# A change to a kernel

A Trainium2 kernel in Tile. Each change is traced through the code before it is run; then its result is given, and at the end why.

## The inputs

From the reference program:

~~~python
kernel_name = 'mk_adj_ffn_d1_adj_512_3b07e3'
def setup_inputs(seed: int = 0):
    np.random.seed(seed)
    _w = jnp.asarray
    def _rec_inputs():
        import jax
        import jax.numpy as jnp
        _gk = jax.random.key(seed)
        x = -0.0005207 + 1.001 * jax.random.normal(jax.random.fold_in(_gk, 1), (4096, 512), jnp.float32)
        _w = (1.0 + jnp.arange(4096, dtype=jnp.float32)) ** -0.5
        _w = _w / _w.mean()
        _pij = jnp.clip(0.00390625 * _w[:, None] * _w[None, :], 0.0, 1.0)
        _a = jax.random.uniform(jax.random.fold_in(_gk, 2), (4096, 4096)) < _pij
        _af = _a.astype(jnp.float32)
        adj = _af
        return x, adj
    x, adj = _rec_inputs()
    def _L0_gnn_setup():
        import jax, jax.numpy as jnp
        import numpy as np
        N = 4096
        INPUT_DIM = 512
        KEY_DIM = 64
        OUT_DIM = 512
        N_HEADS = 8
        IDENTITY_BIAS = 0.01
        MASK_VAL = 1e+16
        def _xavier(key, shape, gain=np.sqrt(2.0)):
            std = gain * np.sqrt(2.0 / (shape[-2] + shape[-1]))
            return jax.random.normal(key, shape, dtype=jnp.float32) * np.float32(std)
        key = jax.random.key(seed)
        kx, ka, kk, kq, kv, ko = jax.random.split(key, 6)
        node_matrix = jax.random.normal(kx, (N, INPUT_DIM), dtype=jnp.float32)
        adjacency_matrix = jax.random.bernoulli(ka, 0.01, (N, N)).astype(jnp.float32)
        Wks = _xavier(kk, (N_HEADS, INPUT_DIM, KEY_DIM))
        Wqs = _xavier(kq, (N_HEADS, INPUT_DIM, KEY_DIM))
        Wvs = _xavier(kv, (N_HEADS, INPUT_DIM, KEY_DIM))
        Wo = _xavier(ko, (N_HEADS, KEY_DIM, OUT_DIM))
        return {'node_matrix': node_matrix, 'adjacency_matrix': adjacency_matrix, 'Wks': Wks, 'Wqs': Wqs, 'Wvs': Wvs, 'Wo': Wo}
    _L0_gnn_all = _L0_gnn_setup()
    _L0_gnn_in = {k: v for k, v in _L0_gnn_all.items() if k in ('Wks', 'Wqs', 'Wvs', 'Wo', )}
    del _L0_gnn_all
    def _L0_ffn_setup():
        import jax, jax.numpy as jnp
        import numpy as np
        B, T, D = (4, 2048, 512)
        E, H, K = (8, 512, 2)
        key = jax.random.key(seed)
        ks = jax.random.split(key, 8)
        s_in = 1.0 / np.sqrt(D)
        s_h = 1.0 / np.sqrt(H)
        return {'x': jax.random.normal(ks[0], (B, T, D), dtype=jnp.float32), 'Wg': jax.random.uniform(ks[1], (D, E), jnp.float32, -s_in, s_in), 'bg': jax.random.uniform(ks[2], (E,), jnp.float32, -s_in, s_in), 'W1': jax.random.uniform(ks[3], (E, D, H), jnp.float32, -s_in, s_in), 'b1': jax.random.uniform(ks[4], (E, H), jnp.float32, -s_in, s_in), 'W2': jax.random.uniform(ks[5], (E, H, H), jnp.float32, -s_h, s_h), 'b2': jax.random.uniform(ks[6], (E, H), jnp.float32, -s_h, s_h)}
    _L0_ffn_all = _L0_ffn_setup()
    _L0_ffn_in = {k: v for k, v in _L0_ffn_all.items() if k in ('Wg', 'bg', 'W1', 'b1', 'W2', 'b2', )}
    del _L0_ffn_all
    return {
        "x": x,
        "adj": adj,
        "L0_gnn_Wks": _L0_gnn_in["Wks"],
        "L0_gnn_Wqs": _L0_gnn_in["Wqs"],
        "L0_gnn_Wvs": _L0_gnn_in["Wvs"],
        "L0_gnn_Wo": _L0_gnn_in["Wo"],
        "L0_ffn_Wg": _L0_ffn_in["Wg"],
        "L0_ffn_bg": _L0_ffn_in["bg"],
        "L0_ffn_W1": _L0_ffn_in["W1"],
        "L0_ffn_b1": _L0_ffn_in["b1"],
        "L0_ffn_W2": _L0_ffn_in["W2"],
        "L0_ffn_b2": _L0_ffn_in["b2"],
    }
~~~

## The kernel

This version passes the check below. Parts that the changes do not touch are left out, as marked.

~~~python
from contextlib import ExitStack
import concourse.bass as bass
import concourse.tile as tile
from concourse import mybir
from concourse.bass import ts
from concourse.masks import make_identity
from concourse._compat import with_exitstack
F32 = mybir.dt.float32
BF16 = mybir.dt.bfloat16
I32 = mybir.dt.int32
U16 = mybir.dt.uint16
AF = mybir.ActivationFunctionType
ALU = mybir.AluOpType
AX = mybir.AxisListType
PSUM = bass.MemoryType.PSUM
DRAM = bass.MemoryType.DRAM
P = 128
# ... lines 18 to 21 left out
ROOM = [
# ... lines 23 to 29 left out
def kernel_body(
# ... lines 31 to 33 left out
    adj: bass.AP,
# ... lines 35 to 41 left out
    b1: bass.AP,
# ... lines 43 to 45 left out
):
    nc = tc.nc
    dram = ctx.enter_context(tc.tile_pool(name="dram", bufs=1, space=DRAM))
    flag_d = dram.tile([1, 1], I32, name="flag_d")
    fast(tc, dram, flag_d, x, adj, Wks, Wqs, Wvs, Wo, Wg, bg, W1, b1, W2, b2, out)
    with tc.tile_pool(name="flag", bufs=1) as fp:
        flag = fp.tile([1, 1], I32, name="flag")
        nc.sync.dma_start(out=flag, in_=flag_d)
        bad = nc.values_load(
            flag[:, 0:1], min_val=0, max_val=1,
            skip_runtime_bounds_check_because="a sum of comparisons, at most 1",
        )
    with tc.If(bad > 0):
        general(tc, x, adj, Wks, Wqs, Wvs, Wo, Wg, bg, W1, b1, W2, b2, out)
def fast(tc, dram, flag_d, x, adj, Wks, Wqs, Wvs, Wo, Wg, bg, W1, b1, W2, b2, out):
    with ExitStack() as ctx:
        _fast(ctx, tc, dram, flag_d, x, adj, Wks, Wqs, Wvs, Wo, Wg, bg, W1, b1, W2, b2, out)
def _fast(ctx, tc, dram, flag_d, x, adj, Wks, Wqs, Wvs, Wo, Wg, bg, W1, b1, W2, b2, out):
    nc = tc.nc
    N, D = x.shape
    H, _, KD = Wks.shape
    E, _, HID = W1.shape
    DC = D // P
    HC = HID // P
    NT = N // P
    TB = 512
    TPB = TB // P
    NP = H * KD // P
# ... lines 74 to 80 stand in the diff
    R = N + P
    NB = (2 * N + E * (P - 1)) // P
    W = D + 4
    ctx.enter_context(tc.manual_schedule())
    kv_d = dram.tile([N + 1, KVW], I32, name="kv_d")
    q_d = dram.tile([P, NP, N], F32, name="q_d")
    xs_d = dram.tile([E * R + P, W], F32, name="xs_d")
    const = ctx.enter_context(tc.tile_pool(name="const", bufs=1))
    ident = const.tile([P, P], F32, name="ident")
    make_identity(nc, ident)
    eye = const.tile([P, P], F32, name="eye")
    nc.vector.tensor_scalar_mul(eye, ident, float(EYE_EXTRA))
    eps = const.tile([P, 1], F32, name="eps")
    nc.vector.memset(eps, EPS)
    bits = const.tile([P, NW, 16], U16, name="bits")
# ... lines 96 to 99 left out
    nc.gpsimd.affine_select(
        out=below, in_=below, pattern=[[1, P]], compare_op=ALU.is_gt, fill=0.0,
# ... lines 102 to 105 left out
    own_words = const.tile([P, NT, NW], U16, name="own_words")
    idx = []
    for i in range(NT):
        idx.append(const.tile([P, sum(ROOM[i])], I32, name=f"idx{i}"))
    over = const.tile([P, NT], F32, name="over")
    sums = const.tile([P, NT, H], F32, name="sums")
    wg = const.tile([P, DC, E], F32, name="wg")
    bg_sb = const.tile([P, E], F32, name="bg_sb")
    count = const.tile([P, E], BF16, name="count")
    nc.vector.memset(count, 0.0)
    start_e = const.tile([P, E], F32, name="start_e")
    nc.gpsimd.iota(start_e, pattern=[[R, E]], base=0, channel_multiplier=0,
                   allow_small_or_imprecise_dtypes=True)
    before = const.tile([P, E, E], F32, name="before")
    nc.vector.memset(before, 0.0)
    for e in range(1, E):
        nc.vector.memset(before[:, e, :e], 1.0)
    blank = const.tile([P, W], F32, name="blank")
# ... lines 124 to 168 stand in the diff
        cls = lp.tile([P, GL, 3, NT], BF16, tag="cls", name=f"cls_{g}")
        nc.vector.tensor_mul(cls[:, :, 1], ind[:, :, 0], ind[:, :, 1])
        nc.vector.tensor_sub(cls[:, :, 0], ind[:, :, 0], cls[:, :, 1])
        nc.vector.tensor_sub(cls[:, :, 2], ind[:, :, 1], cls[:, :, 1])
        C = GL * 3 * NT
        pre = psp.tile([P, GL, 3, NT], F32, tag=ptag, name=f"pre_{g}")
        tot = psp.tile([P, GL, 3, NT], F32, tag=ptag, name=f"tot_{g}")
        flat = cls.rearrange("p t c b -> p (t c b)")
        nc.tensor.matmul(tot.rearrange("p t c b -> p (t c b)"), ones, flat, start=True, stop=True)
        nc.tensor.matmul(pre.rearrange("p t c b -> p (t c b)"), below, flat, start=True, stop=True)
        scan = lp.tile([P, GL, 3, NT], F32, tag="scan", name=f"scan_{g}")
        nc.vector.tensor_tensor_scan(
            scan.rearrange("p t c b -> p (t c b)"), keep, tot.rearrange("p t c b -> p (t c b)"),
            initial=0.0, op0=ALU.mult, op1=ALU.add,
        )
        num = lp.tile([P, GL, 3], F32, tag="num", name=f"num_{g}")
        nc.vector.tensor_copy(num, scan[:, :, :, NT - 1])
        nc.vector.tensor_sub(scan, scan, tot)
        rank = lp.tile([P, GL, 3, NT], F32, tag="rank", name=f"rank_{g}")
        nc.vector.tensor_add(rank, scan, pre)
        room = rooms[g]
        spill = lp.tile([P, GL, 2], F32, tag="spill", name=f"spill_{g}")
        nc.vector.tensor_sub(spill, num[:, :, 0:3:2], room[:, :, 0:3:2])
        nc.vector.tensor_scalar_max(spill, spill, 0.0)
        need = lp.tile([P, GL, 2], F32, tag="need", name=f"need_{g}")
        nc.vector.tensor_add(need[:, :, 0], num[:, :, 1], spill[:, :, 0])
        nc.vector.tensor_add(need[:, :, 1], need[:, :, 0], spill[:, :, 1])
        nc.vector.tensor_tensor(
            over[:, t0 : t0 + GL], need[:, :, 1], room[:, :, 1], op=ALU.is_gt
        )
        shift = lp.tile([P, GL, 2], F32, tag="shift", name=f"shift_{g}")
# ... lines 200 to 202 left out
        base = lp.tile([P, GL], F32, tag="base", name=f"base_{g}")
        nc.vector.tensor_add(base, room[:, :, 0], room[:, :, 1])
        place = lp.tile([P, GL, NT], F32, tag="place", name=f"place_{g}")
        part = lp.tile([P, GL, NT], F32, tag="part", name=f"part_{g}")
        past = lp.tile([P, GL, NT], F32, tag="past", name=f"past_{g}")
        def wide(a):
            return a.unsqueeze(2).to_broadcast(F)
# ... lines 210 to 216 left out
            nc.vector.tensor_scalar_sub(past, past, BIG)
            dst = place if c == 0 else part
            nc.vector.tensor_mul(dst, past, cls[:, :, c])
        nc.vector.tensor_add(place, place, part)
        nc.vector.tensor_add(past, rank[:, :, 1], wide(room[:, :, 0]))
        nc.vector.tensor_scalar_sub(past, past, BIG)
        nc.vector.tensor_mul(past, past, cls[:, :, 1])
        nc.vector.tensor_add(place, place, past)
        whole = lp.tile([P, GL, NT], I32, tag="whole", name=f"whole_{g}")
        nc.vector.tensor_scalar_add(whole, place, BIG)
        low = lp.tile([P, GL, NT], I32, tag="low", name=f"low_{g}")
        nc.vector.tensor_single_scalar(low, whole, P - 1, op=ALU.bitwise_and)
# ... lines 229 to 235 stand in the diff
            slot_p[t0 + t], slot_s[t0 + t] = sp[:, t], ss[:, t]
    slot_p = [None] * NT
# ... lines 238 to 244 stand in the diff
        nc.gpsimd.iota(iota_s, pattern=[[1, 32]], base=0, channel_multiplier=0,
                       allow_small_or_imprecise_dtypes=True)
        key1 = lists_pool.tile([P, 1], F32, name="key1")
# ... lines 248 to 255 stand in the diff
        rooms = []
        for g in range(NT // GL):
            rm = lp.tile([P, GL, 3], F32, name=f"room{g}")
            for t in range(GL):
                for c in range(3):
                    nc.gpsimd.memset(rm[:, t, c : c + 1], float(P * ROOM[g * GL + t][c]))
            rooms.append(rm)
        wp = s1.enter_context(tc.tile_pool(name="wqkv", bufs=1))
        adjp = s1.enter_context(tc.tile_pool(name="adj", bufs=4))
        work = s1.enter_context(tc.tile_pool(name="p1", bufs=2))
        block = s1.enter_context(tc.tile_pool(name="p1b", bufs=1))
        ps_t = s1.enter_context(tc.tile_pool(name="ps1t", bufs=1, space=PSUM))
        ps_m = s1.enter_context(tc.tile_pool(name="ps1m", bufs=3, space=PSUM))
        ps_w = s1.enter_context(tc.tile_pool(name="ps1w", bufs=2, space=PSUM))
        ps_l = s1.enter_context(tc.tile_pool(name="ps1l", bufs=2, space=PSUM))
        words = wp.tile([P, NT, NT, NW], U16, name="words")
        wpat = wp.tile([P, P], F32, name="wpat")
# ... lines 273 to 283 stand in the diff
        zero = wp.tile([1, KVW], I32, name="zero")
        nc.gpsimd.memset(zero, 0)
        nc.gpsimd.dma_start(out=kv_d[0:1, :], in_=zero)
        xts, ats, xns = {}, {}, {}
# ... lines 288 to 298 stand in the diff
        for n, src in (("k", Wks), ("v", Wvs), ("q", Wqs)):
            w[n] = wp.tile([P, DC, H, KD], F32, name=f"w{n}")
            for c in range(DC):
                nc.scalar.dma_start(
                    out=w[n][:, c], in_=src[:, ts(c, P), :].rearrange("h p k -> p h k")
                )
            w[n] = w[n].rearrange("p c h k -> p c (h k)")
        load_x(1)
        load_a(0)
        load_a(1)
        xTs = {}
        def norm(i):
            xt = xts.pop(i)
            stats = work.tile([P, nc.vector.BN_STATS_DIM], F32, tag="stats", name=f"st_{i}")
            nc.vector.bn_stats(stats, xt)
            mv = work.tile([P, nc.vector.BN_AGGR_DIM], F32, tag="mv", name=f"mv_{i}")
            nc.vector.bn_aggr(mv, stats)
            rstd = work.tile([P, 1], F32, tag="rstd", name=f"rstd_{i}")
            nc.scalar.activation(rstd, mv[:, 1:2], AF.Sqrt, bias=eps)
            nc.vector.reciprocal(rstd, rstd)
            xns[i] = work.tile([P, D], F32, tag="xn", name=f"xn_{i}")
            nc.vector.tensor_scalar(
                xns[i], xt, mv[:, 0:1], rstd, op0=ALU.subtract, op1=ALU.mult
            )
        def turn_x(i):
            b, t = divmod(i, TPB)
            xn = xns.pop(i)
            pt = ps_t.tile([P, DC, P], F32, tag="pt", name=f"pt_{i}")
            for c in range(DC):
                nc.tensor.transpose(pt[:, c, :], xn[:, ts(c, P)], ident)
            if t == 0:
# ... lines 330 to 377 stand in the diff
        for i in range(NT):
# ... lines 379 to 385 stand in the diff
                nc.scalar.dma_start(out=wg, in_=Wg.rearrange("(c p) e -> p c e", p=P))
                nc.scalar.dma_start(out=bg_sb, in_=bg.partition_broadcast(P))
                nc.scalar.dma_start(out=xs_d[E * R : E * R + P, :], in_=blank)
# ... lines 389 to 398 stand in the diff
            for c in range(DC):
                nc.tensor.matmul(
                    pk, xT[:, c, ts(t, P)], w["k"][:, c, :], start=(c == 0), stop=(c == DC - 1)
                )
            for c in range(DC):
# ... lines 404 to 416 stand in the diff
                    pq = ps_m.tile([P, TB], F32, tag="mm", name=f"pq_{b}_{p}")
                    for c in range(DC):
                        nc.tensor.matmul(
                            pq, w["q"][:, c, ts(p, P)], xT[:, c, :],
                            start=(c == 0), stop=(c == DC - 1),
# ... lines 422 to 428 stand in the diff
    xs_ = {}
    scatters = []
    with ExitStack() as s2:
        ps_m = s2.enter_context(tc.tile_pool(name="ps_m", bufs=2, space=PSUM))
        ps_o = s2.enter_context(tc.tile_pool(name="ps_o", bufs=2, space=PSUM))
        small = s2.enter_context(tc.tile_pool(name="small", bufs=2, side="right"))
        mid = s2.enter_context(tc.tile_pool(name="mid", bufs=1, side="right"))
        s3 = ExitStack()
        ps_s = s3.enter_context(tc.tile_pool(name="ps_s", bufs=3, space=PSUM))
        ps_k = s3.enter_context(tc.tile_pool(name="ps_k", bufs=1, space=PSUM))
        kvp = s3.enter_context(tc.tile_pool(name="kvp", bufs=9))
        step = s3.enter_context(tc.tile_pool(name="step", bufs=3))
        qp = s3.enter_context(tc.tile_pool(name="qp", bufs=1))
# ... lines 442 to 447 left out
        for i in range(NT):
            ta, tm, tb = ROOM[i]
# ... lines 450 to 452 left out
            while a_ or b_:
                if a_:
                    order.append(a_.pop(0))
                if b_:
                    order.append(b_.pop(0))
            for k, (kind, at) in enumerate(order):
                s = len(steps)
                steps.append(dict(i=i, kind=kind, at=at, k=k, last=k == len(order) - 1))
                for u in range(2 if kind in ("own", "mid") else 1):
                    units.append((s, u))
        first_unit, last_unit = {}, {}
        for n, (s, u) in enumerate(units):
# ... lines 465 to 467 left out
        for s, st in enumerate(steps):
# ... lines 469 to 473 left out
        for n, (s, u) in enumerate(units):
            unit_at.setdefault(s, n)
        later = {}
        def at(n, job):
            later.setdefault(n, []).append(job)
        def gather(s):
            st = steps[s]
            g = kvp.tile([P, KVW], I32, tag="kv", name=f"kv_{s}")
            i = st["i"]
            if st["kind"] == "own":
                nc.sync.dma_start(
                    out=g[:, : 2 * HD], in_=kv_d[1 + i * P : 1 + (i + 1) * P, : 2 * HD]
                )
            else:
                nc.gpsimd.indirect_dma_start(
                    out=g, out_offset=None, in_=kv_d,
                    in_offset=bass.IndirectOffsetOnAxis(
                        ap=idx[i][:, st["at"] : st["at"] + 1], axis=0
# ... lines 492 to 494 left out
            st["wv"] = g[:, 2 * HD :].bitcast(U16)
        def load_q(i):
            q = qzs[i % NQB]
            nc.sync.dma_start(out=q[:KD, :, 0], in_=q_d[:KD, :, ts(i, P)])
            nc.sync.dma_start(out=q[KD:, :, 1], in_=q_d[KD:, :, ts(i, P)])
            xs_[i] = mid.tile([P, W], F32, tag="x", bufs=8, name=f"x_{i}")
            nc.sync.dma_start(out=xs_[i][:, :D], in_=x[ts(i, P), :])
        def turn(s):
            st = steps[s]
            g, i = st["kv"], st["i"]
            pk = ps_k.tile([P, NP, P], F32, tag="k", name=f"pkT_{s}")
            for p in range(NP):
                nc.tensor.transpose(pk[:, p, :], g[:, ts(p, P)], ident)
            kT = step.tile([P, NP, P], F32, tag="kT", name=f"kT_{s}")
            nc.scalar.copy(kT, pk)
            st["kT"] = kT
            if st["kind"] == "own":
                wv, bv = own_words[:, i, :], bits
            else:
                wv = st["wv"][:, i * NW : (i + 1) * NW]
                bv = bits
                if st["kind"] == "a":
                    wv, bv = wv[:, : NW // 2], bits[:, : NW // 2]
                elif st["kind"] == "b":
                    wv, bv = wv[:, NW // 2 :], bits[:, NW // 2 :]
            nw = bv.shape[1]
            t = step.tile([P, NW, 16], U16, tag="t", bufs=4, name=f"t_{s}")
            nc.vector.tensor_tensor(
                t[:, :nw], wv.unsqueeze(2).to_broadcast([P, nw, 16]), bv, op=ALU.bitwise_and
            )
            st["t"] = t[:, :nw].rearrange("p w k -> p (w k)")
            if st["kind"] == "own":
                m = step.tile([P, P], F32, tag="m", bufs=2, name=f"m_{s}")
                nc.vector.scalar_tensor_tensor(
                    m, st["t"], 0.0, eye, op0=ALU.is_gt, op1=ALU.add
# ... lines 530 to 532 left out
        def scores(n):
# ... lines 534 to 537 left out
            ps = ps_s.tile([P, HD], F32, tag="s", name=f"ps_{n}")
            full = kind in ("own", "mid")
            if full:
                for k in range(2):
                    p = 2 * u + k
                    nc.tensor.matmul(
                        ps[:, k * 2 * P : (k + 1) * 2 * P], st["kT"][:, p, :],
                        qz[:, p].rearrange("p a q -> p (a q)"), start=True, stop=True,
                    )
            else:
                h0 = 0 if kind == "a" else HALF
                for p in range(NP):
                    nc.tensor.matmul(
                        ps[:, p * P : (p + 1) * P], st["kT"][:, p, :],
                        qz[:, p, :, h0 : h0 + HALF], start=True, stop=True,
                    )
            e = step.tile([P, HD], F32, tag="e", bufs=2, name=f"e_{n}")
            nc.scalar.activation(e, ps, AF.Exp)
            pr = step.tile([P, HD], F32, tag="pr", bufs=4, name=f"pr_{n}")
            nq = P if full else HALF
            nh = HD // nq
            shape = [P, nh, nq]
            e3, p3 = e.rearrange("p (h q) -> p h q", q=nq), pr.rearrange("p (h q) -> p h q", q=nq)
            if kind == "own":
                nc.vector.tensor_mul(p3, e3, st["m"].unsqueeze(1).to_broadcast(shape))
            else:
                nc.vector.scalar_tensor_tensor(
                    p3, st["t"].unsqueeze(1).to_broadcast(shape), 0.0, e3,
                    op0=ALU.is_gt, op1=ALU.mult,
# ... lines 567 to 580 left out
            else:
                h0 = 0 if kind == "a" else HALF
                nc.vector.tensor_add(
                    acc[:, :, h0 : h0 + HALF], acc[:, :, h0 : h0 + HALF], p3
                )
        def values(n):
# ... lines 587 to 593 left out
            nq = P if full else HALF
            h0 = HALF if kind == "b" else 0
            heads = range(4 * u, 4 * u + 4) if full else range(H)
            for k, h in enumerate(heads):
                p, hd = divmod(h, 2)
                nc.tensor.matmul(
                    o[hd * KD : (hd + 1) * KD, p, h0 : h0 + nq],
                    g[:, HD + h * KD : HD + (h + 1) * KD],
# ... lines 602 to 605 left out
        groups = [list(range(g, g + 4)) for g in range(0, NT - 4, 4)] + [
            [NT - 4, NT - 3], [NT - 2], [NT - 1]
        ]
        group_of = {i: g for g, m in enumerate(groups) for i in m}
        gst = {}
        def end_of(i, n):
            hold = {}
            def copy_o():
                o = mid.tile([P, NP, P], F32, tag="osb", name=f"osb_{i}")
                nc.scalar.copy(o, os_[i])
                hold["o"] = o
            def flip(k):
                pt = ps_m.tile([P, 4, P], F32, tag="m", name=f"paT_{i}_{k}")
                for h in range(4):
                    nc.tensor.transpose(pt[:, h, :], accs[i][:, 4 * k + h, :], ident)
                nc.vector.tensor_reduce(
                    sums[:, i, 4 * k : 4 * k + 4], pt, axis=AX.X, op=ALU.add
                )
            def spread():
# ... lines 625 to 627 left out
                nc.scalar.copy(rb, r.unsqueeze(2).to_broadcast([P, H, KD]))
                hold["rb"] = rb.rearrange("p h k -> p (h k)")
            def scale():
                pr = ps_m.tile([P, NP, P], F32, tag="m", name=f"prT_{i}")
                for p in range(NP):
                    nc.tensor.transpose(pr[:, p, :], hold["rb"][:, ts(p, P)], ident)
                on = mid.tile([P, NP, P], F32, tag="on", name=f"on_{i}")
                nc.vector.tensor_mul(on, hold["o"], pr)
                hold["on"] = on
            def project(c):
                if c == 0:
                    hold["py"] = ps_m.tile([P, D], F32, tag="m", name=f"py_{i}")
                nc.tensor.matmul(
                    hold["py"], hold["on"][:, c, :], wo[:, c, :],
                    start=(c == 0), stop=(c == NP - 1),
                )
            def residual():
# ... lines 645 to 647 left out
                nc.vector.tensor_add(xi, xi, hold["py"])
# ... lines 649 to 666 left out
        def route(g, n):
            m = groups[g]
            G = len(m)
            hold = {}
            def root():
# ... lines 672 to 692 left out
                hold["l"] = small.tile([P, 4, E], F32, tag="l", name=f"l_{g}")
# ... lines 694 to 701 left out
            def flip(k):
                i = m[k]
                pt = ps_m.tile([P, DC, P], F32, tag="m", name=f"px_{i}")
# ... lines 705 to 727 left out
                    same = small.tile([P, E, E], F32, tag="same", name=f"same_{g}_{k}")
# ... lines 729 to 734 left out
            def place():
# ... lines 736 to 738 left out
                upto = small_tile("upto", [5, E], BF16)
# ... lines 740 to 751 left out
            def pick():
                r, l, pl = hold["rank"][:, :G], hold["l"][:, :G], hold["place"][:, :G]
                top = small_tile("top", [2, 4])
                slot = small_tile("slot", [2, 4])
                for j in range(2):
                    is_j = small_tile(f"is{j}", [4, E])
                    nc.vector.tensor_single_scalar(is_j[:, :G], r, float(j), op=ALU.is_equal)
                    got = small_tile(f"got{j}", [4, E])
# ... lines 760 to 815 left out
        U, S = len(units), len(steps)
# ... lines 817 to 862 left out
        nc.tensor.matmul(pn, ones, count, start=True, stop=True)
# ... lines 864 to 892 left out
        nc.vector.tensor_reduce(tiles_e, more, axis=AX.X, op=ALU.add)
        none = tail.tile([P, E], F32, name="none")
        nc.vector.memset(none, 0.0)
        upto = tail.tile([P, E], F32, name="upto_e")
        nc.vector.tensor_tensor_scan(
            upto, tiles_e, none, initial=0.0, op0=ALU.add, op1=ALU.add
# ... lines 899 to 908 left out
        nc.vector.tensor_reduce(expert, past, axis=AX.X, op=ALU.add)
        nc.vector.tensor_mul(past, past, tiles_e.unsqueeze(1).to_broadcast([P, NB, E]))
        first = tail.tile([P, NB], F32, name="first")
        nc.vector.tensor_reduce(first, past, axis=AX.X, op=ALU.add)
# ... lines 913 to 939 left out
    with ExitStack() as s4:
        work = s4.enter_context(tc.tile_pool(name="p4", bufs=2))
        bbp = s4.enter_context(tc.tile_pool(name="bb", bufs=1, side="right"))
        ps_x = s4.enter_context(tc.tile_pool(name="ps_x", bufs=2, space=PSUM))
        ps_h = s4.enter_context(tc.tile_pool(name="ps_h", bufs=2, space=PSUM))
        ps_t = s4.enter_context(tc.tile_pool(name="ps_t", bufs=2, space=PSUM))
# ... lines 946 to 952 left out
        rows, es, xTs, hs, hTs = {}, {}, {}, {}, {}
# ... lines 954 to 961 left out
        def turn(b):
            pt = ps_x.tile([P, DC, P], F32, tag="x", name=f"pt_e{b}")
# ... lines 964 to 983 left out
        def turn_hidden(b):
            pt = ps_t.tile([P, HC, P], F32, tag="t", name=f"pht_{b}")
# ... lines 986 to 1027 left out
def general(ctx, tc, x, adj, Wks, Wqs, Wvs, Wo, Wg, bg, W1, b1, W2, b2, out):
    nc = tc.nc
    N, D = x.shape
    H, _, KD = Wks.shape
    E, _, HID = W1.shape
    DC = D // P
    HC = HID // P
    NT = N // P
    TB = 512
    NTB = N // TB
    TPB = TB // P
    NP = H * KD // P
    QW = 1024
    NQ = N // QW
    GT = 4
    NG = NT // GT
    const = ctx.enter_context(tc.tile_pool(name="const", bufs=1))
    dram = ctx.enter_context(tc.tile_pool(name="dram", bufs=1, space=DRAM))
    ident = const.tile([P, P], F32, name="ident")
# ... lines 1047 to 1065 left out
    def transposed(psum, dst, src, name):
        pt = psum.tile([P, DC, P], F32, tag="pt", name=f"pt_{name}")
# ... lines 1068 to 1070 left out
    with tc.tile_pool(name="kv", bufs=1) as kv:
        kT = kv.tile([P, NP, N], F32, name="kT")
        v = kv.tile([P, NT, H * KD], F32, name="v")
        with tc.tile_pool(name="wqkv", bufs=1) as wp, tc.tile_pool(
            name="p1", bufs=3
        ) as work, tc.tile_pool(name="p1b", bufs=2) as block, tc.tile_pool(
            name="ps1t", bufs=2, space=PSUM
        ) as ps_t, tc.tile_pool(name="ps1", bufs=4, space=PSUM) as ps:
# ... lines 1079 to 1086 left out
            for b in range(NTB):
# ... lines 1088 to 1095 left out
                for p in range(NP):
                    pk = ps.tile([P, TB], F32, tag="mm", name=f"pk_{b}_{p}")
# ... lines 1098 to 1119 left out
        with tc.tile_pool(name="wo", bufs=1) as wop, tc.tile_pool(
            name="adj", bufs=NQ + 1
        ) as adjp, tc.tile_pool(name="sc", bufs=2 * NQ) as scp, tc.tile_pool(
            name="pT", bufs=3
        ) as pTp, tc.tile_pool(name="p2", bufs=2) as work, tc.tile_pool(
            name="p2o", bufs=1
        ) as single, tc.tile_pool(name="small", bufs=3) as small, tc.tile_pool(
            name="ps_s", bufs=2, space=PSUM
        ) as ps_s, tc.tile_pool(name="ps_t", bufs=2, space=PSUM) as ps_t, tc.tile_pool(
            name="ps_o", bufs=1, space=PSUM
        ) as ps_o, tc.tile_pool(name="ps_e", bufs=1, space=PSUM) as ps_e:
# ... lines 1131 to 1134 left out
            q_in, x_in, bias, rinv, po = {}, {}, {}, {}, {}
# ... lines 1136 to 1142 left out
                    a = adjp.tile([P, QW], F32, tag="adj", name=f"adj_{i}_{j}")
# ... lines 1144 to 1188 left out
            def values(i, h, s):
                if h == 0:
                    po[i] = ps_o.tile([P, H, KD], F32, tag="o", name=f"po_{i}")
                def flip(g):
                    pt = ps_t.tile([P, GT, P], F32, tag="t", name=f"pt_{i}_{h}_{g}")
# ... lines 1194 to 1218 left out
            def project(i, o):
                xt = x_in.pop(i)
                pt = ps_e.tile([P, NP, P], F32, tag="e", name=f"poT_{i}")
# ... lines 1222 to 1235 left out
            done = None
            for n, (i, h) in enumerate(items):
# ... lines 1238 to 1240 left out
                if done is not None:
                    project(*done)
                    done = None
                values(i, h, s)
                if h == H - 1:
                    done = (i, normalize(i))
# ... lines 1247 to 1250 left out
    W = D + 2
    xs_d = dram.tile([E * R + P, W], F32, name="xs_d")
    with tc.tile_pool(name="wffn", bufs=1) as wp, tc.tile_pool(name="route", bufs=1) as rp:
# ... lines 1254 to 1273 left out
        before = rp.tile([P, E, E], F32, name="before")
# ... lines 1275 to 1277 left out
        count = rp.tile([P, E], BF16, name="count")
# ... lines 1279 to 1286 left out
        with tc.tile_pool(name="p3", bufs=3) as work, tc.tile_pool(
            name="p3s", bufs=3
        ) as small, tc.tile_pool(name="ps3t", bufs=2, space=PSUM) as ps_t, tc.tile_pool(
            name="ps3", bufs=2, space=PSUM
        ) as ps, tc.tile_pool(name="ps3p", bufs=2, space=PSUM) as ps_p:
            for i in range(NT):
# ... lines 1293 to 1295 left out
                rows = [work.tile([P, W], F32, tag=f"row{k}", name=f"row{k}_{i}") for k in range(2)]
# ... lines 1297 to 1313 left out
                same = small.tile([P, E, E], F32, tag="same", name=f"same_{i}")
# ... lines 1315 to 1328 left out
                slot = small.tile([P, 2], F32, tag="slot", name=f"slot_{i}")
                for k in range(2):
                    is_k = small.tile([P, E], F32, tag=f"is{k}", name=f"is{k}_{i}")
                    nc.vector.tensor_single_scalar(is_k, rank, float(k), op=ALU.is_equal)
                    got = small.tile([P, E], F32, tag=f"got{k}", name=f"got{k}_{i}")
# ... lines 1334 to 1337 left out
                    got = small.tile([P, E], F32, tag=f"at{k}", name=f"at{k}_{i}")
# ... lines 1339 to 1375 left out
            upto = rp.tile([P, E], F32, name="upto")
            nc.vector.tensor_tensor_scan(
                upto, tiles_e, none, initial=0.0, op0=ALU.add, op1=ALU.add
# ... lines 1379 to 1415 left out
        with tc.tile_pool(name="p4", bufs=2) as work, tc.tile_pool(
            name="ps_x", bufs=2, space=PSUM
        ) as ps_x, tc.tile_pool(name="ps_h", bufs=2, space=PSUM) as ps_h, tc.tile_pool(
            name="ps_t", bufs=2, space=PSUM
        ) as ps_t, tc.tile_pool(name="ps_y", bufs=2, space=PSUM) as ps_y:
            rows, es, xTs, bs, hs, hTs = {}, {}, {}, {}, {}, {}
# ... lines 1422 to 1451 left out
            def turn_hidden(b):
                pt = ps_t.tile([P, HC, P], F32, tag="t", name=f"pht_{b}")
# ... lines 1454 to 1495 left out
def kernel(**inputs):
# ... lines 1497 to 1503 left out
    for name in _INS:
        a = _np.ascontiguousarray(inputs[name])
        arrays[f"in_{name}_dram"] = a
        args.append(
            nc.dram_tensor(
# ... lines 1509 to 1511 left out
    for i, (shape, dtype) in enumerate(_OUTS):
        dt = _mybir.dt.from_np(_np.dtype(dtype))
        args.append(nc.dram_tensor(f"out_{i}_dram", shape, dt, kind="ExternalOutput").ap())
# ... lines 1515 to 1518 left out
~~~

## The check

Each version is built for the chip and then run in the instruction-level simulator with its race detector on. The run must end, and the outputs must be finite and agree with the reference within bounds. A version can fail by a data race, a semaphore race, a deadlock, NaN or inf, wrong values, a read of memory that it has not written, or a refusal by the build. The simulator fills memory that was never written with NaN and refuses most reads of bytes that still belong to an earlier tile. Tile gives a tile its slot at its first write; tiles of one tag take their slots in the order in which the code first writes them, while other ready work may be reordered; a deadlock over slots is found when the kernel is built.

## Change 1, to the kernel above

~~~diff
--- before.py
+++ after.py
@@ -74,7 +74,8 @@
     HD = H * KD
     NW = P // 16
     GL = 4
-    CW = NW + 2
+    CW = 32
+    CH = 1024
     KVW = 2 * HD + NT * NW // 2
     BIG = 4096.0
     HALF = P // 2
@@ -124,45 +125,52 @@
     nc.vector.memset(blank, 0.0)
     nc.gpsimd.iota(blank[:, D : D + 1].bitcast(I32), pattern=[[0, 1]], base=N,
                    channel_multiplier=1)
-    def queue_lists(i, ohp, rp, psp, ptag):
-        T = sum(ROOM[i])
-        hold = {}
-        def rows():
-            eq = rp.tile([P, NT, T], BF16, tag="eq", name=f"eq_{i}")
+    class Lists:
+        def __init__(self, i):
+            self.i = i
+            self.ohs = {}
+        def rows(self):
+            i, T = self.i, sum(ROOM[self.i])
+            eq = rrp.tile([P, NT, T], BF16, tag="eq", name=f"eq_{i}")
             nc.vector.tensor_tensor(
                 eq, slot_s[i].unsqueeze(2).to_broadcast([P, NT, T]),
                 iota_s[:, :T].unsqueeze(1).to_broadcast([P, NT, T]), op=ALU.is_equal,
             )
-            r = rp.tile([P, 2, NT, T], BF16, tag="r", name=f"r_{i}")
-            nc.vector.tensor_scalar_mul(r[:, 0], eq, key1)
+            self.r = rs_[i % 2]
+            nc.vector.tensor_scalar_mul(self.r[:, :, 0, :T], eq, key1)
             nc.vector.tensor_mul(
-                r[:, 1], eq, iota_s[:, :NT].unsqueeze(2).to_broadcast([P, NT, T])
+                self.r[:, :, 1, :T], eq, iota_s[:, :NT].unsqueeze(2).to_broadcast([P, NT, T])
             )
-            hold["r"] = r
-            hold["ps"] = psp.tile([P, 2, T], F32, tag=ptag, name=f"pidx_{i}")
-        def blocks(b0, b1):
+            if T < sum(ROOM[max(i - 2, 0)]):
+                U = sum(ROOM[max(i - 2, 0)])
+                nc.gpsimd.memset(self.r[:, :, :, T:U], 0.0)
+        def signs(self, b0, b1):
             for b in range(b0, b1):
-                oh = ohp.tile([P, P], BF16, tag="oh", name=f"oh_{i}_{b}")
-                nc.vector.tensor_single_scalar(
-                    oh, iota_p, slot_p[i][:, b : b + 1], op=ALU.is_equal
-                )
+                oh = ohp.tile([P, P], BF16, tag="oh", name=f"oh_{self.i}_{b}")
+                nc.scalar.activation(
+                    oh, iota_p, AF.Sign, bias=slot_p[self.i][:, b : b + 1], scale=1.0
+                )
+                self.ohs[b] = oh
+        def count(self):
+            self.ps = ps_l.tile([2 * 32, P], F32, tag="l", name=f"pidx_{self.i}")
+            for b in range(NT):
                 nc.tensor.matmul(
-                    hold["ps"], oh, hold["r"][:, :, b, :], start=(b == 0), stop=(b == NT - 1)
-                )
-        def done():
-            lo = rp.tile([P, T], F32, tag="lo", name=f"lo_{i}")
-            nc.scalar.copy(lo, hold["ps"][:, 0])
-            key = rp.tile([P, T], F32, tag="key", name=f"key_{i}")
-            nc.vector.scalar_tensor_tensor(
-                key, hold["ps"][:, 1], float(P), lo, op0=ALU.mult, op1=ALU.add
-            )
-            nc.vector.tensor_scalar_min(idx[i], key, float(N))
-        jobs = [rows]
-        step = 8
-        for b0 in range(0, NT, step):
-            jobs.append(lambda b0=b0: blocks(b0, b0 + step))
-        jobs.append(done)
-        return jobs
+                    self.ps, self.r[:, b].rearrange("p a t -> p (a t)"), self.ohs.pop(b),
+                    start=(b == 0), stop=(b == NT - 1),
+                )
+        def differ(self):
+            i = self.i
+            o = rrp.tile([2 * 32, P], F32, tag="so", name=f"so_{i}")
+            nc.scalar.copy(o, self.ps)
+            d = rrp.tile([2 * 32, P], F32, tag="sd", name=f"sd_{i}")
+            nc.vector.tensor_sub(d[:, 1:], o[:, 1:], o[:, : P - 1])
+            nc.vector.tensor_add(d[:, 0:1], o[:, 0:1], o[:, P - 1 :])
+            self.d = d
+        def finish(self):
+            i, T = self.i, sum(ROOM[self.i])
+            pk = ps_l.tile([P, 32], F32, tag="l", name=f"pkey_{i}")
+            nc.tensor.matmul(pk, self.d, pick_keys, start=True, stop=True)
+            nc.vector.tensor_scalar_min(idx[i], pk[:, :T], float(N))
     def places(g, ind, lp, psp, ptag):
         t0 = g * GL
         F = [P, GL, NT]
@@ -229,7 +237,7 @@
         high = lp.tile([P, GL, NT], I32, tag="high", name=f"high_{g}")
         nc.vector.tensor_single_scalar(high, whole, 7, op=ALU.logical_shift_right)
         sp = lp.tile([P, GL, NT], F32, tag="sp", name=f"sp_{g}")
-        nc.vector.tensor_copy(sp, low)
+        nc.vector.tensor_scalar(sp, low, -1.0, 0.5, op0=ALU.mult, op1=ALU.add)
         ss = lp.tile([P, GL, NT], BF16, tag="ss", name=f"ss_{g}")
         nc.vector.tensor_copy(ss, high)
         for t in range(GL):
@@ -238,7 +246,7 @@
     slot_s = [None] * NT
     with ExitStack() as s1:
         lists_pool = s1.enter_context(tc.tile_pool(name="lists", bufs=1))
-        iota_p = lists_pool.tile([P, P], BF16, name="iota_p")
+        iota_p = lists_pool.tile([P, P], F32, name="iota_p")
         nc.gpsimd.iota(iota_p, pattern=[[1, P]], base=0, channel_multiplier=0,
                        allow_small_or_imprecise_dtypes=True)
         iota_s = lists_pool.tile([P, 32], BF16, name="iota_s")
@@ -248,8 +256,14 @@
         nc.gpsimd.iota(key1, pattern=[[0, 1]], base=1, channel_multiplier=1,
                        allow_small_or_imprecise_dtypes=True)
         lp = s1.enter_context(tc.tile_pool(name="places", bufs=1))
-        ohp = s1.enter_context(tc.tile_pool(name="oh", bufs=6))
+        ohp = s1.enter_context(tc.tile_pool(name="oh", bufs=48))
         rrp = s1.enter_context(tc.tile_pool(name="rr", bufs=1))
+        rs_ = [rrp.tile([P, NT, 2, 32], BF16, name=f"rs{k}") for k in range(2)]
+        for r in rs_:
+            nc.gpsimd.memset(r, 0.0)
+        pick_keys = rrp.tile([2 * 32, 32], F32, name="pick_keys")
+        nc.vector.tensor_scalar_mul(pick_keys[:32], ident[:32, :32], 0.5)
+        nc.vector.tensor_scalar_mul(pick_keys[32:], ident[32:64, 32:64], 0.5 * P)
         keep = lp.tile([P, GL * 3 * NT], BF16, name="keep")
         nc.vector.memset(keep, 1.0)
         nc.vector.memset(keep.rearrange("p (a b) -> p a b", b=NT)[:, :, 0:1], 0.0)
@@ -273,11 +287,13 @@
         nc.vector.tensor_copy(wpat, bits.rearrange("p w k -> p (w k)"))
         nc.vector.tensor_mul(wpat, wpat, ident)
         pw_f = wp.tile([P, CW], F32, name="pw_f")
+        nc.vector.memset(pw_f, 0.0)
         nc.vector.tensor_reduce(
             pw_f[:, :NW], wpat.rearrange("p (w k) -> p w k", k=16), axis=AX.X, op=ALU.add
         )
         nc.vector.tensor_reduce(
-            pw_f[:, NW:], ident.rearrange("p (w k) -> p w k", k=HALF), axis=AX.X, op=ALU.add
+            pw_f[:, NW : NW + 2], ident.rearrange("p (w k) -> p w k", k=HALF), axis=AX.X,
+            op=ALU.add,
         )
         pw = wp.tile([P, CW], BF16, name="pw")
         nc.vector.tensor_copy(pw, pw_f)
@@ -288,11 +304,16 @@
         def load_x(i):
             xts[i] = work.tile([P, D], F32, tag="xt", bufs=3, name=f"xt_{i}")
             nc.sync.dma_start(out=xts[i], in_=x[ts(i, P), :])
-        def load_a(i):
-            ats[i] = adjp.tile([P, N], F32, tag="adj", name=f"adj_{i}")
-            for k in range(2):
+        NC = N // CH
+        NCHUNK = NT // GL * NC
+        def load_a(k):
+            g, c = divmod(k, NC)
+            ats[k] = adjp.tile([P, GL, CH], F32, tag="adj", name=f"adj_{k}")
+            for h in range(2):
+                t0 = g * GL + 2 * h
                 nc.sync.dma_start(
-                    out=ats[i][:, ts(k, N // 2)], in_=adj[ts(i, P), ts(k, N // 2)]
+                    out=ats[k][:, 2 * h : 2 * h + 2],
+                    in_=adj[t0 * P : (t0 + 2) * P, ts(c, CH)].rearrange("(t q) k -> q t k", q=P),
                 )
         load_x(0)
         w = {}
@@ -330,48 +351,70 @@
                 xTs[b] = block.tile([P, DC, TB], F32, tag="xT", bufs=2, name=f"xT_{b}")
             nc.scalar.copy(xTs[b][:, :, ts(t, P)], pt)
         inds = {}
-        list_jobs = []
-        def run_jobs(k):
-            for _ in range(k):
-                if list_jobs:
-                    list_jobs.pop(0)()
-        def masks(i):
-            a = ats.pop(i)
-            nc.vector.tensor_max(a[:, ts(i, P)], a[:, ts(i, P)], ident)
+        wst = {}
+        waiting = []
+        def masks(k):
+            g, c = divmod(k, NC)
+            a = ats.pop(k)
+            if c == g * GL * P // CH:
+                for t in range(GL):
+                    k0 = (g * GL + t) * P - c * CH
+                    nc.vector.tensor_max(a[:, t, k0 : k0 + P], a[:, t, k0 : k0 + P], ident)
             view = a.bitcast(BF16)
-            pwd = ps_w.tile([P, NT, CW], F32, tag="w", name=f"pwd_{i}")
-            for j in range(NT):
-                nc.tensor.matmul(
-                    pwd[:, j, :], view[:, 2 * j * P + 1 : 2 * (j + 1) * P : 2], pw,
-                    start=True, stop=True,
-                )
-            return pwd
-        def keep_masks(i, pwd):
-            nc.vector.tensor_copy(words[:, :, i, :], pwd[:, :, :NW])
-            g, r = divmod(i, GL)
-            if r == 0:
+            for h in range(CH // 512):
+                pwd = ps_w.tile([P, 512], F32, tag="w", name=f"pwd_{k}_{h}")
+                for t in range(GL):
+                    nc.tensor.matmul(
+                        pwd[32 * t : 32 * t + CW, :], pw,
+                        view[:, t, 2 * h * 512 + 1 : 2 * (h + 1) * 512 : 2],
+                        start=True, stop=True,
+                    )
+                ws = work.tile([P, 512], F32, tag="ws", bufs=3, name=f"ws_{k}_{h}")
+                nc.scalar.copy(ws, pwd)
+                wst[k, h] = ws
+        def turn_masks(k):
+            g, c = divmod(k, NC)
+            if c == 0:
                 inds[g] = lp.tile([P, GL, 2, NT], BF16, tag="ind", bufs=2, name=f"ind_{g}")
-            nc.vector.tensor_single_scalar(
-                inds[g][:, r].rearrange("p h b -> p b h"), pwd[:, :, NW:], 0.0, op=ALU.is_gt
-            )
-            nc.vector.memset(inds[g][:, r, :, i : i + 1], 0.0)
-            nc.vector.tensor_copy(own_words[:, i, :], words[:, i, i, :])
-            if r == GL - 1:
-                run_jobs(len(list_jobs))
+            for h in range(CH // 512):
+                ws = wst.pop((k, h))
+                pt = ps_w.tile([P, 4, GL, 32], F32, tag="w", name=f"pwt_{k}_{h}")
+                for m in range(4):
+                    nc.tensor.transpose(
+                        pt[:, m].rearrange("p t w -> p (t w)"), ws[:, ts(m, P)], ident
+                    )
+                b0 = (c * CH + h * 512) // P
+                nc.vector.tensor_copy(
+                    words[:, b0 : b0 + 4, g * GL : (g + 1) * GL, :], pt[:, :, :, :NW]
+                )
+                nc.vector.tensor_single_scalar(
+                    inds[g][:, :, :, b0 : b0 + 4].rearrange("p t h b -> p b t h"),
+                    pt[:, :, :, NW : NW + 2], 0.0, op=ALU.is_gt,
+                )
+            if c == NC - 1:
+                for t in range(GL):
+                    i = g * GL + t
+                    nc.vector.memset(inds[g][:, t, :, i : i + 1], 0.0)
+                o0 = g * GL * (NT + 1)
+                nc.vector.tensor_copy(
+                    own_words[:, g * GL : (g + 1) * GL, :],
+                    words.rearrange("p b i w -> p (b i) w")[
+                        :, o0 : o0 + (GL - 1) * (NT + 1) + 1 : NT + 1, :
+                    ],
+                )
                 places(g, inds[g], lp, ps_l, "l")
-                for k in range(GL):
-                    list_jobs.extend(queue_lists(g * GL + k, ohp, rrp, ps_l, "l"))
-            if i == NT // 2 - 1 or i == NT - 1:
-                h0 = 0 if i < NT // 2 else NT // 2
-                nc.sync.dma_start(
-                    out=kv_d[1:, 2 * HD + h0 * NW // 2 : 2 * HD + (h0 + NT // 2) * NW // 2]
-                    .rearrange("(b p) w -> p b w", p=P),
-                    in_=words.rearrange("p b i w -> p b (i w)")[
-                        :, :, h0 * NW : (h0 + NT // 2) * NW
-                    ].bitcast(I32),
-                )
+                waiting.extend(Lists(g * GL + t) for t in range(GL))
+                if g % 4 == 3:
+                    h0 = g // 4 * (NT // 2)
+                    nc.sync.dma_start(
+                        out=kv_d[1:, 2 * HD + h0 * NW // 2 : 2 * HD + (h0 + NT // 2) * NW // 2]
+                        .rearrange("(b p) w -> p b w", p=P),
+                        in_=words.rearrange("p b i w -> p b (i w)")[
+                            :, :, h0 * NW : (h0 + NT // 2) * NW
+                        ].bitcast(I32),
+                    )
         LEAD = 4
-        upto = [0] + [min(NT, -(-(i + 1) * NT // (NT - LEAD))) for i in range(NT)]
+        upto = [0] + [min(NCHUNK, -(-(i + 1) * NCHUNK // (NT - LEAD))) for i in range(NT)]
         loaded = 2
         norm(0)
         turn_x(0)
@@ -379,7 +422,7 @@
             b, t = divmod(i, TPB)
             if i + 2 < NT:
                 load_x(i + 2)
-            while loaded < min(NT, upto[i + 1] + 2):
+            while loaded < min(NCHUNK, upto[i + 1] + 2):
                 load_a(loaded)
                 loaded += 1
             if i == 2:
@@ -389,10 +432,13 @@
                 nc.scalar.dma_start(out=out[N : N + P, :], in_=blank[:, :D])
             if i + 1 < NT:
                 norm(i + 1)
-            got = [(k, masks(k)) for k in range(upto[i], upto[i + 1])]
-            run_jobs(4)
-            for k, pwd in got:
-                keep_masks(k, pwd)
+            chunks = list(range(upto[i], upto[i + 1]))
+            todo = [waiting.pop(0) for _ in range(min(len(waiting), 1 if i < NT - 1 else 99))]
+            for k in chunks[:1]:
+                masks(k)
+            for l in todo:
+                l.rows()
+                l.signs(0, 8)
             xT = xTs[b]
             pk = ps_m.tile([P, HD], F32, tag="mm", name=f"pk_{i}")
             pv = ps_m.tile([P, HD], F32, tag="mm", name=f"pv_{i}")
@@ -404,13 +450,24 @@
                 nc.tensor.matmul(
                     pv, xT[:, c, ts(t, P)], w["v"][:, c, :], start=(c == 0), stop=(c == DC - 1)
                 )
+            for l in todo[:1]:
+                l.signs(8, 16)
             if i + 1 < NT:
                 turn_x(i + 1)
+            for k in chunks[:1]:
+                turn_masks(k)
             kvr = work.tile([P, 2 * HD], F32, tag="kvr", name=f"kvr_{i}")
             nc.scalar.copy(kvr[:, :HD], pk)
             nc.vector.tensor_copy(kvr[:, HD:], pv)
             nc.sync.dma_start(out=kv_d[1 + i * P : 1 + (i + 1) * P, : 2 * HD], in_=kvr.bitcast(I32))
-            run_jobs(3)
+            for k in chunks[1:]:
+                masks(k)
+                turn_masks(k)
+            for n, l in enumerate(todo):
+                l.signs(16 if n == 0 else 8, NT)
+                l.count()
+            for l in todo:
+                l.differ()
             if t == TPB - 1:
                 qT = block.tile([P, NP, TB], F32, tag="qT", name=f"qT_{b}")
                 for p in range(NP):
@@ -422,7 +479,8 @@
                         )
                     nc.scalar.mul(qT[:, p, :], pq, KD ** -0.5)
                 nc.sync.dma_start(out=q_d[:, :, ts(b, TB)], in_=qT)
-        run_jobs(len(list_jobs))
+            for l in todo:
+                l.finish()
     tail = ctx.enter_context(tc.tile_pool(name="tail", bufs=1))
     wff = ctx.enter_context(tc.tile_pool(name="wff", bufs=1))
     w1 = wff.tile([P, E, DC, HID], F32, name="w1")
~~~

### Trace

1. The hunks in order.
- Constants: `CW` 10 to 32, new `CH = 1024`.
- `queue_lists` becomes class `Lists`: tiles `eq`, `oh`, `so`, `sd`, shared `rs_[i % 2]`, PSUM tag "l" for `pidx` and `pkey`.
- `places`: `sp` now holds 0.5 - low.
- Setup: `iota_p` F32, `ohp` 6 to 48 buffers, two `rs_` tiles, `pick_keys`.
- `pw_f`: memset, then columns 0..7 and 8..9.
- `load_a`: chunks [P, 4, 1024].
- `masks` and `keep_masks` become `masks` and `turn_masks`, with `ws` (3 buffers) and PSUM tag "w".
- The job queue becomes `waiting`; `run_jobs` is gone; the loop pops lists into `todo`, counts, differs and finishes them.

2. Constants and `pw_f`. NW = 8, so columns 8 and 9 take the two half sums and columns 10..31 keep the memset zero. All 32 columns are written before `tensor_copy(pw, pw_f)`. Closed.

3. `load_a`. NC = 4 and NCHUNK = 8 * 4 = 32. Each half moves [128, 2, 1024] on both sides. The tile is 16 KiB per partition, as before. At i=0 `upto[1]` = 2, so chunks 0..3 fill the four slots; at i=1 chunk 4 replaces chunk 0, whose `masks(0)` stands in trip 0. Closed by `while loaded < min(NCHUNK, upto[i + 1] + 2)`.

4. `masks`. Does the stride pick the high halves? For h=1 the slice 1025:2048:2 has 512 elements. The four outputs start at partitions 0, 32, 64 and 96 in one 2 KiB bank. The Trainium skill (PSUM page) makes a zero region bank by quadrant, so the four `start=True` matmuls do not clear each other, and different column tiles may share a bank. The diagonal: g=1 gives c=0, k0 = 512..896, ending at 1024; g=2 gives c=1, k0 = 0. Closed.

5. `turn_masks`. A transpose of `ws[:, ts(m, P)]` puts 32t + w on the free axis; `pt` is 4 * 4 * 32 * 4 = 2048 bytes, one bank. `words[:, b0 : b0 + 4, ...]` and `pt[:, :, :, :NW]` both have shape [P, 4, 4, 8]. The own-word slice for g=7 starts at 924 and ends at 1024, with step 33: four entries, in range. `ws` has at most two live tiles, since each `masks(k)` is turned before the next. Closed.

6. Sign arithmetic. Sign(q + 0.5 - low) is +1 from q = low on and -1 before it. Adjacent columns differ by 2 at q = low only, and column 0 takes o[0] + o[127], which is 2 only when low = 0. `pick_keys` carries 0.5 and 0.5 * 128, so key1 + 128 * block results. For a list alone the values are right. Operands: the bias is an F32 [P, 1] column, and `d` [64, 128] against `pick_keys` [64, 32] contracts over 64. Closed.

7. How long do lists wait? `upto[n]` = ceil(8n/7) while below 32. Last chunks of groups (3, 7, 11, 15, 19, 23, 27, 31) fall in trips 2, 6, 9, 13, 16, 20, 23, 27. One list is popped per trip, before that trip's `turn_masks`. After trip 6: 4 waiting. Trips 7, 8 and 9 pop three, leaving list 7; then trip 9 runs `places(2, ...)` and adds four, giving 5.

8. What does list 7 still need then? Its `slot_p[7]` and `slot_s[7]` are slices of `sp_1` and `ss_1`. `lp` is `tile_pool(name="places", bufs=1)`, and `sp` and `ss` use tags "sp" and "ss" with no other count. So the first writes of `sp_2` and `ss_2` in trip 9 need the slots of `sp_1` and `ss_1`, which stay held until list 7's `rows` and `signs` in trip 10. The removed `run_jobs(len(list_jobs))` drained every list before `places`; nothing replaces it.

9. Does that close into a cycle? In code order on VectorE, `tensor_copy(ss, high)` for group 2 waits for list 7's `is_equal`, a later instruction on the same queue. That is a deadlock if code order is kept, as `tc.manual_schedule()` suggests. If ready work may be moved ahead, list 7's `rows` has no need of group 2 and could go first. So the question is whether a cycle exists under any order.

10. Last trip. Continuing the count: waiting is 5 after trip 13, 6 after 16, 6 after 20, 7 after 23 and 7 after 27. Trips 28 to 30 pop three. Trip 31 takes `99`, so `todo` is lists 28, 29, 30, 31.

11. Slots in trip 31. `ps_l` has 2 slots of tag "l"; first-write order is `pidx_28`, `pidx_29`, `pidx_30`, `pidx_31`, then `pkey_28`. `rrp` has `bufs=1`, so "so" and "sd" have one slot each.
- `pkey_28` needs `pidx_30` or `pidx_31` released. `pidx_30` is released by `nc.scalar.copy(o, self.ps)` into `so_30`, and `pidx_31` by the copy into `so_31`, which comes after `so_30`.
- `so_30` needs `so_29` released by list 29's `tensor_sub` and `tensor_add` into `sd_29`.
- `sd_29` needs `sd_28` released by `nc.tensor.matmul(pk, self.d, ...)` of list 28.
- That matmul is the first write of `pkey_28`.
The ring closes. Each link is a slot or data dependence, not a queue order, and the order within a tag is fixed, so moving other work cannot open it.

12. A correction on the oh count: 8 * 4 + 8 + 16 = 56 sign tiles are written before `count()` of list 28, above 48 slots, which also blocks if the code order is walked strictly; early matmuls could drain it otherwise. It is not needed for step 11.

13. Another fault in trip 31: `self.r = rs_[i % 2]` gives lists 28 and 30 the same tile. `rows()` of 30 overwrites it before `count()` of 28 reads it, so lists 28 and 29 would get wrong keys. The run would have to get past step 11 to show it.

14. Space. `oh` grows by 42 * 256 = 10752 bytes, `ws` adds 6144 and the two `rs_` tiles take 8192, less the removed `r`. Other pools are partly left out, so the total cannot be formed.

15. Ranking. The slot ring of step 11 is certain on every schedule, and step 8 blocks earlier if code order is kept. Both are slot deadlocks that the build finds, ahead of the wrong keys of step 13. The forecast is a deadlock over slots; a refusal for space is the residual alternative.

Verdict before the run: it deadlocks (chance of passing: 3 in 100).

### Result

The version deadlocked.

~~~text
DeadlockException: Deadlock detected!
Tile sp_2_1989 (needed by I-1990, InstTensorScalarPtr from kernel.py::240) is waiting for a slot of tag 'sp' of pool 'places' (bufs=1); all of that tag's slots are held by sp_1_1348.
If the tiles on a line above must be live at the same time, raise bufs= for their tag or give some of them another tag.
  line 1573, in kernel: with _tile.TileContext(nc) as tc:
~~~

## Trying a fix

Step 8 of the trace found this fault. The message's sp_2 is group 2's `sp`, and sp_1, which holds the only slot of tag 'sp' in 'places' (bufs=1), is group 1's, still owed to list 7. Tag "ss" has the same slip. Steps 11 and 13 name the trip 31 faults, also mended.

~~~diff
--- before.py
+++ after.py
@@ -237,7 +237,7 @@
         high = lp.tile([P, GL, NT], I32, tag="high", name=f"high_{g}")
         nc.vector.tensor_single_scalar(high, whole, 7, op=ALU.logical_shift_right)
-        sp = lp.tile([P, GL, NT], F32, tag="sp", name=f"sp_{g}")
+        sp = lp.tile([P, GL, NT], F32, tag="sp", bufs=2, name=f"sp_{g}")
         nc.vector.tensor_scalar(sp, low, -1.0, 0.5, op0=ALU.mult, op1=ALU.add)
-        ss = lp.tile([P, GL, NT], BF16, tag="ss", name=f"ss_{g}")
+        ss = lp.tile([P, GL, NT], BF16, tag="ss", bufs=2, name=f"ss_{g}")
         nc.vector.tensor_copy(ss, high)
         for t in range(GL):
@@ -434,5 +434,5 @@
                 norm(i + 1)
             chunks = list(range(upto[i], upto[i + 1]))
-            todo = [waiting.pop(0) for _ in range(min(len(waiting), 1 if i < NT - 1 else 99))]
+            todo = [waiting.pop(0) for _ in range(min(len(waiting), 1))]
             for k in chunks[:1]:
                 masks(k)
@@ -482,4 +482,10 @@
             for l in todo:
                 l.finish()
+        for l in waiting:
+            l.rows()
+            l.signs(0, NT)
+            l.count()
+            l.differ()
+            l.finish()
     tail = ctx.enter_context(tc.tile_pool(name="tail", bufs=1))
     wff = ctx.enter_context(tc.tile_pool(name="wff", bufs=1))
~~~

At most three lists of the previous group wait when `places` runs, and none of the group before it, so two slots of "sp" and "ss" suffice. Lists 29 to 31 now run one by one after the loop: each uses 32 of 48 "oh" slots, and `rs_`, "so" and "sd" are free in turn. The slots add 768 bytes per partition. The unknown space total and a value or race fault hidden so far are the remaining risks. Chance of passing: 72 in 100.

The patched version passed the check.

The pass confirms that the slot wait of step 8 is gone and that the check finds no other fault in the patched version; the patched version was not run on a chip. The patch cures the fault. It gives up draining lists 29 to 31 inside trip 31, beside that trip's matmuls. The "ss" slot and the drain after the loop were not tested alone, so the pass does not show that either is necessary; for the drain, the ring of step 11 is the argument. The `else 8` in `l.signs(16 if n == 0 else 8, NT)` is now never taken.

## Why change 1 failed

The rule, from the check and the message: a tile takes its slot at its first write, and, when all of that tag's slots are held, only once an old tile's readers and writers are done. Before the change, `run_jobs(len(list_jobs))` emptied the queue ahead of each `places`. The readers of `sp` are now `signs` on ScalarE. Those of list 7 likely stand behind the `AF.Sqrt` of `norm(11)`, whose `bn_aggr` follows the blocked write on VectorE.

On a chip. The build stops while the instructions are being ordered, so no program exists and nothing reaches a chip.

The trace in hindsight. Steps 7 and 8 decided it, and they hold. Step 9 left open whether ready work could move ahead; the result shows that it did not move far enough to free the slot. Step 9 argued through `ss` on VectorE, while `sp` is written first and blocks first, likely through ScalarE.

Step 15 put the ring of step 11 first because it needs no queue order. Recounted, that ring closes, but the build stopped earlier, so no run shows it. Step 13's overwrite of `rs_` is likewise not run. The patched version has neither: `todo` holds at most one list, and the rest are finished one by one after the loop.

Step 9 leaned on `manual_schedule`, whose rules are not printed. Step 14 left its total open; the pass shows that the patched version fits.

To carry over. When a change turns a full drain of queued jobs into a paced one, count by trip what is still queued or only partly done when the next producer runs, and compare the tiles those jobs read with the `bufs` of their tags.
